# A change to a kernel

A Trainium2 kernel in raw Bass. Each change is traced through the code before it is run; then its result is given, and at the end why.

## The inputs

From the reference program:

~~~python
kernel_name = 'mk_cond_resid_d4_seqx_r8_055f47'
~~~

The reference program's inputs, by name, type and shape:

~~~text
x: float32 [8, 128, 512]
itok_B_2_6: int32 [8]
itok_B_1_7: int32 [8]
itok_B_0_23: int32 [8]
itok_Bx16_0_63: int32 [8, 16]
itok_B_207_1644: int32 [8]
L0_cond_W_gate: float32 [1376, 512]
L0_cond_W_up: float32 [1376, 512]
L0_cond_W_down: float32 [512, 1376]
L0_cond_A_gate: float32 [1, 16, 16, 512]
L0_cond_B_gate: float32 [1, 16, 1376, 16]
L0_cond_A_up: float32 [1, 16, 16, 512]
L0_cond_B_up: float32 [1, 16, 1376, 16]
L0_cond_A_down: float32 [1, 16, 16, 1376]
L0_cond_B_down: float32 [1, 16, 512, 16]
L1_cond_weight: float32 [512, 512]
L1_cond_bias: float32 [512]
L1_cond_lora_a_weights: float32 [8, 16, 512]
L1_cond_lora_b_weights: float32 [8, 512, 16]
L1_cond_scaling_factors: float32 [8]
L2_cond_W: float32 [512, 512]
L2_cond_b: float32 [512]
L2_cond_lora_As: float32 [32, 512, 16]
L2_cond_lora_Bs: float32 [32, 16, 512]
L3_cond_Wq: float32 [4096, 512]
L3_cond_Wk: float32 [1024, 512]
L3_cond_Wv: float32 [1024, 512]
L3_cond_Wo: float32 [512, 4096]
L3_cond_q_norm_w: float32 [128]
L3_cond_k_norm_w: float32 [128]
L3_cond_k_cache: float32 [64, 32, 8, 128]
L3_cond_v_cache: float32 [64, 32, 8, 128]
~~~

## The kernel

This version passes the check below. Parts that the changes do not touch are left out, as marked.

~~~python
from collections import namedtuple
from contextlib import ExitStack
import numpy as np
import concourse.bass as bass
from concourse import mybir
F32 = mybir.dt.float32
F32R = mybir.dt.float32r
I32 = mybir.dt.int32
F16 = mybir.dt.float16
ALU = mybir.AluOpType
ACT = mybir.ActivationFunctionType
AX = mybir.AxisListType
P = 128
B, S, H = 8, 128, 512
KT = H // P
R = 16
# ... lines 17 to 23 left out
D, HQ, HK = 128, 32, 8
REP = HQ // HK
# ... lines 26 to 30 left out
G = 2
NPAIR = HK // G
HP = G * REP
# ... lines 34 to 39 left out
FIRST = 1
ROUND = 1.5 * 2.0 ** 23
NRING = 8
BLOCK = 32
NCHUNK = 3 * KT + HP
PASSES = ((0, 0), (0, 1), (1, 0))
HALF = REP // 2
# ... lines 47 to 53 left out
    def value(self, back=0):
        return self.base + (self.n - back)
def build_program(nc, a):
# ... lines 57 to 61 left out
    with ctx:
# ... lines 63 to 66 left out
        bank = [ctx.enter_context(nc.psum_tensor(f"bank{i}", [P, 512], F32)) for i in range(2)]
# ... lines 68 to 246 left out
        def b_chunk(j):
            i = [j < e for _, e in B_TILES].index(True)
# ... lines 249 to 256 left out
        with nc.Block() as block:
            @block.sync
            def _(sp):
                pages_of, load_keys, load_rope, load_values, load_weights, turn_probs, run_attention = attention.sync(sp)
                def load_x(c):
                    for k in range(KT):
                        sp.dma_start(xT[:, k, half(c)], a["x_in"][:, k, half(c)]).then_inc(s_x[c * KT + k], 16)
# ... lines 264 to 267 left out
                def adapter_of(i, count):
                    held = [sp.alloc_register(f"adapter{i}_{b}") for b in range(B)]
                    sp.load(held, adapters[0:1, i, :])
                    return [sp.snap(r, donate=True, min_val=0, max_val=count - 1) for r in held]
                load_x(0)
                load_x(1)
                sp.wait_ge(s_small, 16)
                own = adapter_of(0, R)
                for b in range(B):
                    sp.dma_start(a_raw[:, b, :], a["a_gate_up"][bass.ds(own[b], 1)].rearrange("o p n -> (o p) n")).then_inc(s_araw, 16)
# ... lines 278 to 283 left out
                for j in range(2, FT):
                    sp.wait_ge(s_wlo0, 2 * (j - 1))
                    load_gate_up(j)
                    if j == 3:
                        for b in range(B):
                            sp.dma_start(ad_raw[:, b, :], a["a_down"][bass.ds(own[b], 1)].rearrange("o p n -> (o p) n")).then_inc(s_adraw, 16)
# ... lines 290 to 295 left out
                own = adapter_of(1, 8)
                sp.wait_ge(s_act, 2 * FT)
                for b in range(B):
                    sp.dma_start(flat(a12_raw[0][:, b], "k r"), a["a1"][bass.ds(own[b], 1)].rearrange("o p n -> (o p) n")).then_inc(s_a12[0], 16)
# ... lines 300 to 302 left out
                own = adapter_of(2, 32)
                for b in range(B):
                    sp.dma_start(flat(a12_raw[1][:, b], "k r"), a["a2"][bass.ds(own[b], 1)].rearrange("o p n -> (o p) n")).then_inc(s_a12[1], 16)
# ... lines 306 to 317 left out
                load_weights(0, 0, 6)
                sp.wait_ge(s_d, 2 * FT)
                load_weights(0, 6, NRING)
                sp.wait_ge(s_grp, 2 * KT)
                load_keys(0, 0, pages)
                load_weights(0, NRING, 3 * KT)
# ... lines 324 to 327 left out
                load_weights(0, 3 * KT, 4 * KT)
# ... lines 329 to 333 left out
                load_weights(0, 4 * KT, NCHUNK)
# ... lines 335 to 349 left out
            def _(pool):
                prepare, low_weights, number_keys, split_keys, clear_bias, run_attention = attention.gpsimd(pool)
# ... lines 352 to 379 left out
                low_weights(0, 0, 1)
                pool.wait_ge(s_tloh, 4)
                low_weights(0, 1, 3)
                pool.wait_ge(s_xl, 3 * KT)
                low_weights(0, 3, 7)
                pool.wait_ge(s_mask, 5)
                low_weights(0, 7, 9)
                pool.wait_ge(s_mask, 6)
                low_weights(0, 9, 11)
                pool.wait_ge(s_xl, 5 * KT)
                number_keys()
                low_weights(0, 11, 3 * KT)
# ... lines 392 to 400 left out
            def _(pe):
# ... lines 402 to 569 left out
            def _(act_e):
# ... lines 571 to 739 left out
            def _(dve):
# ... lines 741 to 1018 left out
def build_attention(nc, a, tensor, sem, bank, wide, tail, ident, seq_f, table, prime, ss, var, rs, nt, first_root, mx, nm, den, rden, rden_rows, q_scale,
# ... lines 1020 to 1028 left out
    w_ring = [place(32768 + i * 2048 if i < 6 else 151552 + (i - 6) * 2048, f"w_ring{i}", [P, H]) for i in range(NRING)]
# ... lines 1030 to 1033 left out
    pr_third = place(145408, "pr_third", [P, HALF, NK])
    pr = [pr_third[:, h, :] for h in range(HALF)] + [place(163840 + h * 2560, f"pr{REP + HALF + h}", [P, NK]) for h in range(HALF)]
    raw0, raw = (place(o, n, [P, REP, NK]) for n, o in (("first_raw", 135168), ("raw", 45056)))
    parts0, parts = ([place(o, f"{n}{i}", [P, 2, HALF, NK], F16) for i, o in enumerate(at)] for n, at in (("first_parts", (110592, 50176)), ("parts", (135168, 140288))))
    turned0 = place(82944, "turned0", [P, 2, HALF * JT, S], F16)
    turned = [[turned0[:, 0], turned0[:, 1]], [place(o, f"turned1_{i}", [P, HALF * JT, S], F16)[:, :, :] for i, o in enumerate((183296, 205824))]]
    turned_third = [place(145408 + i * 2560, f"turned_third{i}", [P, HALF * JT, S], F16)[:, :, :] for i in range(2)]
    spread = place(140288, "spread", [P, G, REP * S])
# ... lines 1042 to 1068 left out
    s_wl = [sem(f"weight_chunk_loaded{i}") for i in range(NRING)]
# ... lines 1070 to 1086 left out
    s_spread = sem("one_over_denominators_spread")
    s_norm = sem("values_normalised")
# ... lines 1089 to 1099 left out
    s_half = sem("probs_first_part_ready")
# ... lines 1101 to 1106 left out
    c_free = [sem(f"chunk_free{i}") for i in range(2)]
# ... lines 1108 to 1112 left out
    def weight_place(i, part):
        if i < KT:
            return wkvT[:, part, i, :]
        if i < 3 * KT:
            return wqT[i // KT - 1][:, part, i % KT, :]
        return woT[part][:, i - 3 * KT, :]
    def chunks_done(pair, count):
        return pair * NCHUNK + count
    def uses(slot):
        return len(range(slot, NCHUNK, NRING))
    def loaded(pair, i):
        return pair * (16 * uses(i % NRING)) + 16 * (i // NRING + 1)
    def room(pair, i):
        return chunks_done(pair, i - NRING + 1) if i >= NRING else chunks_done(pair - 1, i + NRING * (uses(i) - 1) + 1)
    EARLY = {"next": ((0, 1), (2,), (3, 4), (5, 6, 7)), "out": ((), (), (12, 13, 14), (15, 16, 17)), None: ((),) * 4}
    def late(extra, h, first_unit):
        if extra == "next":
            return [h + 8] if h < 4 else []
        if extra == "out" and first_unit:
            return [h + 17] if h < 3 else []
        return [h + 14] if extra == "out" and h in (4, 5) else []
    def chunk_pair(pair, extra):
        return pair + 1 if extra == "next" else pair
    k_pages = a["k_pages"]
# ... lines 1137 to 1143 stand in the diff
        done = min(max(b - THIRDS[0], 0), len(THIRDS)) if isinstance(b, int) else b - THIRDS[0]
        return done + pair * len(THIRDS)
    ROOT_STEPS = 12
    def second_queries_late(pair, b, front, back):
        if front and back and isinstance(b, int) and (b == 0 or pair == 0 and b == 1):
            return pair + 1
        return 0
    def turns(eng, turn):
        def before(n):
            return [n * TURN[i] + FRONT[i] - TURN[i] for i in range(2)]
        turn(0, 0, [0, 0], True, False, False, "out", False, True)
        turn(0, 1, before(1), True, True, False, None, True, True)
        for pair in range(NPAIR):
            if pair:
                turn(pair, 0, before(pair * B), True, True, True, None, True, True)
                turn(pair, 1, before(pair * B + 1), True, True, True, "out", True, True)
# ... lines 1160 to 1166 stand in the diff
    def head(h):
        i = h if h < REP else h + G
        return slice(i, i + 1)
    def gpsimd(pool):
        def prepare():
            for i, primed in enumerate((s_vs, s_pv, s_carry, c_free[0], c_free[1], t_free[0], t_free[1],
                                        s_sfree, s_o, s_yadd, s_rope, s_klo)):
                nc.gpsimd.memset(prime[:, i:i + 1], 0.0).then_inc(primed, FIRST)
            nc.gpsimd.memset(prime[:, 17:18], 0.0).then_inc(s_sfull, HP)
            nc.gpsimd.memset(rden[:, :], 1.0).then_inc(s_keyno, 1)
            nc.gpsimd.memset(tick[:, 1:3], 0.0).then_inc(s_keyno, 1)
            pool.wait_ge(s_keyno, 2)
        def number_keys():
            nc.gpsimd.iota(key_no[:, :], [[1, L]], base=0, channel_multiplier=0,
                           allow_small_or_imprecise_dtypes=True).then_inc(s_keyno, 1)
        def clear_bias():
            nc.gpsimd.memset(bias[:, L:NK], 0.0).then_inc(s_keyno, 1)
        CARRIES = 7
        THIRD_CARRIES = CARRIES + 2
        NCARRY = CARRIES * B + 2 * len(THIRDS)
        def carry(n):
            pool.wait_ge(s_carry, n + FIRST)
            nc.gpsimd.tensor_tensor(tick[:, 2:3], tick[:, 1:2], tick[:, 1:2], ALU.add).then_inc(s_carry, 1)
        def split_keys(u, n):
# ... lines 1191 to 1197 left out
                                    ALU.subtract).then_inc(s_klo, 1)
        def low_weights(pair, first, end):
            for i in range(first, end):
                pool.wait_ge(s_whi, chunks_done(pair, i + 1))
                nc.gpsimd.tensor_tensor(weight_place(i, 1), w_ring[i % NRING][:, :], weight_place(i, 0), ALU.subtract).then_inc(s_wlo, 1)
        def share_room(u, stored):
            if stored:
                pool.wait_ge(s_out, u * 16 - 16)
            nc.gpsimd.tensor_tensor(tick[:, 3:4], tick[:, 1:2], tick[:, 1:2], ALU.add).then_inc(s_yfree, 1)
        def add_share(u, b, n):
            pool.wait_ge(s_yadd, u + 1 + FIRST)
            carry(n)
            nc.gpsimd.dma_start(out[bass.ds(b, 1)].rearrange("o p h -> (o p) h"), y[:, :], accum_op=ALU.add).then_inc(s_out, 16)
        def split_values(u, n, high_too):
            if high_too:
                pool.wait_ge(s_vnew, u + 1)
                pool.wait_ge(s_v, u * (16 * NPP) + 16 * NPP)
                pool.wait_ge(s_pv, u * G + FIRST)
                carry(n)
                nc.gpsimd.tensor_copy(vt[0][:, :, :], v_raw[:, :, :]).then_inc(s_vhi, 1)
                pool.wait_ge(s_vhi, u + 1)
            else:
                pool.wait_ge(s_vhi, u + 1)
                carry(n)
            nc.gpsimd.tensor_tensor(vt[1][:, :, :], v_raw[:, :, :], vt[0][:, :, :], ALU.subtract).then_inc(s_vs, 1)
        def halve(u, before, n, k, first_turn, rest_too):
            pool.wait_ge(s_exp, u * HP + HALF * (k + 1))
            carry(n)
            src, dst = (raw0, parts0) if first_turn else (raw, parts)
            nc.gpsimd.tensor_copy(dst[k][:, 0], src[:, k * HALF:(k + 1) * HALF, :]).then_inc(s_half, 1)
            if rest_too:
                make_rest(u, before, k, first_turn)
        def make_rest(u, before, k, first_turn):
            pool.wait_ge(s_half, u * 2 + before + (k + 1))
            src, dst = (raw0, parts0) if first_turn else (raw, parts)
            nc.gpsimd.tensor_tensor(dst[k][:, 1], src[:, k * HALF:(k + 1) * HALF, :], dst[k][:, 0], ALU.subtract).then_inc(s_rest[k], HALF)
        def halve_third(u, before, n):
            pool.wait_ge(s_exp, u * HP + 3 * HALF)
            for i in range(2):
                pool.wait_ge(s_turned[0][i], (u + before) * 16 + 16)
            carry(n)
            nc.gpsimd.tensor_copy(parts[0][:, 0], pr_third[:, :, :]).then_inc(s_half, 1)
            pool.wait_ge(s_half, u * 2 + before + 3)
            nc.gpsimd.tensor_tensor(parts[0][:, 1], pr_third[:, :, :], parts[0][:, 0], ALU.subtract).then_inc(s_rest[0], HALF)
        def low_turned_third(u, before, n):
            pool.wait_ge(s_turned[0][1], (u + before) * 16 + 32)
            pool.wait_ge(s_pv, u * G + 1 + FIRST)
            carry(n)
            nc.gpsimd.tensor_copy(prT[1][:, 0:HALF].rearrange("p h j q -> p (h j) q"), turned_third[1]).then_inc(s_tl, 1)
        def low_turned(u, before, n, k):
            pool.wait_ge(s_turned[k][1], (u if k else u + before) * 16 + 16)
            if k:
                pool.wait_ge(s_th[0], u + before + 1)
                pool.wait_ge(s_tl, u * 2 + before + 1)
            carry(n)
            nc.gpsimd.tensor_copy(prT[1][:, k * HALF:(k + 1) * HALF].rearrange("p h j q -> p (h j) q"), turned[k][1]).then_inc(s_tl, 1)
        def turn(pair, b, n, share, then_x, extra=None, rest_low=None, left=()):
            u = unit(pair, b)
            before = thirds(pair, b)
            own = chunk_pair(pair, extra)
            first_turn = extra and share is None
            if extra == "next":
                low_weights(own, 0, 2)
            if share is not None and not has_third(b - 1):
                add_share(u - 2, share, n)
                n = n + 1
            if not first_turn:
                pool.wait_ge(s_rope, u * G + G + FIRST)
                split_keys(u, n)
                n = n + 1
            if has_third(b - 1):
                low_turned_third(u - 1, thirds(pair, b - 1), n)
                add_share(u - 2, share, n + 1)
                n = n + 2
            if left:
                low_weights(0, *left)
            if extra == "next":
                low_weights(own, 2, 2 * KT)
            elif extra == "out" and not first_turn:
                low_weights(own, 3 * KT, 4 * KT - 1)
            if first_turn:
                pool.wait_ge(s_grp, 6 * KT)
                clear_bias()
            if not has_third(b - 1):
                share_room(u, share is not None)
            if extra == "out" and not first_turn:
                low_weights(own, 4 * KT - 1, 4 * KT + 1)
            if first_turn:
                rest_low(2)
                rest_low(3)
                pool.wait_ge(s_xl, 6 * KT)
                for i in (4, 7):
# ... lines 1290 to 1296 stand in the diff
                make_rest(u, before, 1, True)
                pool.wait_ge(s_x6, 16)
                pool.wait_ge(s_xs[1], 16 * 2)
                split_values(u, n + 2, False)
            else:
                split_values(u, n, not extra)
                halve(u, before, n + 1, 0, False, extra != "next")
# ... lines 1304 to 1309 stand in the diff
                if extra == "next":
                    pool.wait_ge(s_rest[1], u * HALF + HALF)
                    low_weights(own, 2 * KT, 3 * KT)
                elif extra == "out":
                    low_weights(own, 4 * KT + 1, NCHUNK)
# ... lines 1315 to 1346 stand in the diff
    def sync(sp):
        def pages_of(site, pair, b):
            held = [sp.alloc_register(f"page{site}_{pair}_{j}") for j in range(NPP)]
            sp.load(held, table[0:1, bass.ds(b, 1), :].rearrange("p b j -> p (b j)"))
            return [sp.snap(r, donate=True, min_val=0, max_val=PAGES - 1) for r in held]
        def load_keys(pair, b, pages, first=0, end=NPP):
            sp.wait_ge(s_klo, unit(pair, b) + FIRST)
            for j in range(first, end):
                page = pages[j]
                sp.dma_start(k_raw[:, j, :, :].rearrange("p g s -> p (g s)"),
                             k_pages[pair, bass.ds(page, 1)].rearrange("o d n -> (o d) n")).then_inc(s_k, 16)
        def load_rope(pair, b):
            sp.wait_ge(s_rope, unit(pair, b) * G + FIRST)
            sp.dma_start(rope[:, :, :].rearrange("p i d -> p (i d)"),
                         rope_scratch[bass.ds(b, 1)].rearrange("o p n -> (o p) n")).then_inc(s_ropel, 16)
        def load_values(pair, b, pages, first=0, end=NPP):
            sp.wait_ge(s_vs, unit(pair, b) + FIRST)
            for j in range(first, end):
                page = pages[j]
                i = j % (P // PSIZE)
                sp.dma_start(v_raw[i * PSIZE:(i + 1) * PSIZE, j // (P // PSIZE), :],
                             v_pages[pair, bass.ds(page, 1)].rearrange("o s n -> (o s) n")).then_inc(s_v, 16)
        def load_weights(pair, first, end):
            for i in range(first, end):
                if not isinstance(pair, int) or i >= NRING:
                    sp.wait_ge(s_wlo, room(pair, i))
                chunk = a["pair_weights"][pair * NCHUNK + i] if isinstance(pair, int) else a["pair_weights"][bass.ds(pair * NCHUNK + i, 1)].rearrange("o p n -> (o p) n")
                sp.dma_start(w_ring[i % NRING][:, :], chunk).then_inc(s_wl[i % NRING], 16)
        def turn_part(pair, b, k, i):
            u, before = unit(pair, b), thirds(pair, b)
            first_turn = isinstance(u, int) and u == 0
            src = parts0 if first_turn else parts
# ... lines 1379 to 1381 left out
            if first_turn and (k, i) == (0, 1):
                sp.wait_ge(s_x6, 16)
            if i:
                sp.wait_ge(s_rest[k], (u if k else u + before) * HALF + HALF)
# ... lines 1386 to 1389 left out
        def turn_third(pair, b):
            u, before = unit(pair, b), thirds(pair, b)
            sp.wait_ge(s_rest[0], (u + before) * HALF + 2 * HALF)
            for i in range(2):
                sp.sem_inc(s_seen, 1)
                sp.dma_start_transpose(turned_third[i], parts[0][:, i].rearrange("p h n -> p (h n)")).then_inc(s_turned[0][i], 16)
        def turn_probs(pair, b):
            for k, i in ((0, 0), (0, 1), (1, 0), (1, 1)):
                turn_part(pair, b, k, i)
        def load_unit(site, pair, b):
            pages = pages_of(site, pair, b)
            if has_third(b - 1):
                load_rope(pair, b)
                load_keys(pair, b, pages, 0, NPP - 2)
                turn_part(pair, b - 1, 0, 0)
                load_keys(pair, b, pages, NPP - 2)
                turn_part(pair, b - 1, 0, 1)
                turn_part(pair, b - 1, 1, 0)
                turn_part(pair, b - 1, 1, 1)
                load_values(pair, b, pages, 0, VALUES_FIRST)
                turn_third(pair, b - 1)
                load_values(pair, b, pages, VALUES_FIRST)
            else:
                load_rope(pair, b)
                load_keys(pair, b, pages, 0, KEYS_FIRST)
                turn_probs(pair, b - 1)
                load_keys(pair, b, pages, KEYS_FIRST)
# ... lines 1417 to 1432 stand in the diff
                load_rope(pair + 1, 0)
                load_keys(pair + 1, 0, pages, 0, KEYS_FIRST)
                turn_probs(pair, B - 1)
                load_keys(pair + 1, 0, pages, KEYS_FIRST)
                load_weights(pair + 1, 3 * KT, 4 * KT)
                load_values(pair + 1, 0, pages)
                load_weights(pair + 1, 4 * KT, NCHUNK)
                pages = pages_of(4, pair, 1)
                load_rope(pair + 1, 1)
                load_keys(pair + 1, 1, pages, 0, KEYS_FIRST)
                turn_probs(pair + 1, 0)
                load_keys(pair + 1, 1, pages, KEYS_FIRST)
                load_values(pair + 1, 1, pages)
# ... lines 1446 to 1452 stand in the diff
            sp.dma_start(w_ring[0][:, :], out[B - 1]).then_inc(s_last, 16)
            sp.wait_ge(s_lastadd, 1)
            sp.dma_start(out[B - 1], w_ring[1][:, :]).then_inc(s_laststored, 16)
            sp.wait_ge(s_laststored, 16)
        return pages_of, load_keys, load_rope, load_values, load_weights, turn_probs, run
    def tensor_engine(pe, rest):
        def turn(pair, b, before, front, back, share, extra, projected, ahead):
            n, u, w = unit(pair, b), unit(pair, b - 1), unit(pair, b - 2)
            full = [Count(c, before[i]) for i, c in enumerate(c_full)]
            def begin(i):
                pe.wait_ge(c_free[i], full[i].value() + FIRST)
            before_back, third = thirds(pair, b - 1), back and has_third(b - 1)
            first_turn = isinstance(b, int) and b == 0
            NPROD = KT * len(PASSES)
            AHEAD = [0] + [1 + 3 * h for h in range(HP - 1)] + [2 * NPROD]
            def project(i, w, first=0, count=NPROD, ready=None, x=xTb if back else xh[:, 0]):
                if first == 0:
                    begin(i)
                for step in range(first, first + count):
                    k, (x_part, w_part) = step // 3, PASSES[step % 3]
                    if ready is not None and step % 3 == 0:
                        pe.wait_ge(s_wlo, ready + k + 1)
                    last = nc.tensor.matmul(bank[i][:, :], x[:, x_part, k, :], w[:, w_part, k, :],
# ... lines 1476 to 1479 left out
            def project_ahead(first, end):
                if first == 0 and end:
                    pe.wait_ge(s_xt, n * 16 + 16)
                while first < end:
                    which, step = divmod(first, NPROD)
                    if which and step == 0 and second_queries_late(pair, b, front, back):
                        pe.wait_ge(s_second_root, second_queries_late(pair, b, front, back) * ROOT_STEPS)
                    count = min(end - first, NPROD - step)
                    project(*first_two[which], step, count, chunks_done(pair + 1, which * KT) if extra == "next" else None, xTb)
# ... lines 1489 to 1494 left out
            def probs_of(g, j):
                return [pr[i][:, j * P:(j + 1) * P] for i in range(HALF if third else 0, REP)]
# ... lines 1497 to 1535 left out
            elif front:
# ... lines 1537 to 1543 left out
            shares_first = share and first_turn
            if front and not shares_first:
                project(0, wqT[1], ready=chunks_done(pair, 2 * KT) if first_turn else None)
# ... lines 1547 to 1549 left out
            def output(place, of, h0, m):
# ... lines 1551 to 1555 left out
                for o_part, w_parts in ((0, (0, 1)), (1, (0,))):
                    if g and o_part:
                        pe.wait_ge(s_o, of * G + g + 1 + FIRST)
                    for h in range(h0, h0 + m):
                        if share and front and not o_part and (h == 0 or h > REP):
                            pe.wait_ge(s_wlo, chunks_done(pair, 0) if isinstance(b, int) and b < 2 else chunks_done(pair, 3 * KT + max(h, REP) + 1))
# ... lines 1562 to 1565 left out
            if share:
# ... lines 1567 to 1569 left out
            if front and shares_first:
                project(0, wqT[1], ready=chunks_done(pair, 2 * KT))
            if back and not front:
# ... lines 1573 to 1575 left out
            by_pairs = front and back and not share
            if front:
                pe.wait_ge(s_step, n * NSTEP + TURNED)
                transposes(1, [ra[:, i, :] for i in range(REP)])
            if back:
                pe.wait_ge(s_th[0], u + before_back + 1)
# ... lines 1582 to 1585 left out
                if by_pairs:
                    sums(0, range(JT), (0, 1), 0, 0, HALF)
                    pe.wait_ge(s_tl, u * 2 + before_back + 1)
                    sums(0, range(JT), (0,), 1, 0, HALF)
                    pe.wait_ge(s_th[1], u + 1)
                    sums(0, range(JT), (0, 1), 0, HALF)
                else:
                    highs = sums(0, range(JT), (0, 1), 0)
                low_heads = HALF if by_pairs else 0
                if third:
# ... lines 1596 to 1598 left out
                    pe.wait_ge(s_tl, u * 2 + before_back + 2)
                    sums(0, range(JT), (0,), 1).then_inc(s_pv, 1)
                    probs_wide(1, 1)
                elif front:
                    pe.wait_ge(s_tl, u * 2 + before_back + 2)
                    sums(0, (0, 1), (0,), 1, low_heads)
                    if not share or shares_first:
                        begin(0)
                    probs_wide(1, 0)
                else:
                    highs.then_inc(s_ph, 1)
                    pe.wait_ge(s_tl, u * 2 + before_back + 2)
                    sums(0, range(JT), (0,), 1).then_inc(s_pv, 1)
            if front:
                if not back:
                    rest.fourth_quarter()
                if not third:
                    pe.wait_ge(s_rope, n * G + 2 + FIRST)
                    transposes(0, [ra[:, REP + i, :] for i in range(G)])
            if back and front and not third:
                sums(0, (2, 3), (0,), 1, low_heads)
                probs_wide(1, 1)
            if front:
                transposes(1, [ra[:, REP + G + i, :] for i in range(REP)])
                rotated = full[1].value()
            if back and front:
                if not third:
                    sums(0, (JT - 1,), (0,), 1, low_heads).then_inc(s_pv, 1)
                transposes(0, probs_of(1, JT - 1))
            if third:
                pe.wait_ge(s_yadd, u + FIRST)
                pe.wait_ge(s_th[0], u + before_back + 2)
# ... lines 1631 to 1637 left out
                pe.wait_ge(s_tl, u * 2 + before_back + 3)
# ... lines 1639 to 1646 left out
            if back and not front:
                output(tail[0], u, 0, REP)
                output(tail[0], u, REP, REP).then_inc(s_y, 1)
            if front:
# ... lines 1651 to 1656 left out
                for h in range(HP):
                    if h == REP:
                        pe.wait_ge(c_free[1], rotated + FIRST)
# ... lines 1660 to 1667 left out
        turns(pe, turn)
    def scalar(act):
        ac = nc.scalar
        def high_weights(pair, i):
            act.wait_ge(s_wl[i % NRING], loaded(pair, i))
            ac.copy(weight_place(i, 0), w_ring[i % NRING][:, :]).then_inc(s_whi, 1)
        def turn(pair, b, before, front, back, share, extra, projected, ahead, rest):
            n, u, w = unit(pair, b), unit(pair, b - 1), unit(pair, b - 2)
            full0 = Count(c_full[0], before[0])
            before_front, before_back, third = thirds(pair, b), thirds(pair, b - 1), back and has_third(b - 1)
            first_head = HALF if third else 0
# ... lines 1679 to 1682 left out
            def load_x(b):
                act.dma_start(xTb[:, :, :, :].rearrange("p i k c -> p (i k c)").bitcast(F32),
                              x_scratch[bass.ds(b, 1)].rearrange("o p n -> (o p) n")).then_inc(s_xt, 16)
            def squares(i, h0, m):
# ... lines 1687 to 1693 left out
                last.then_inc(c_free[i], 1)
# ... lines 1695 to 1697 left out
            def high_probs(w):
                act.wait_ge(t_full[w], u + 1)
                if not front:
# ... lines 1701 to 1703 left out
            def high_turned_third():
                act.wait_ge(s_turned[0][0], (u + before_back) * 16 + 32)
                ac.copy(prT[0][:, 0:HALF].rearrange("p h j q -> p (h j) q"), turned_third[0]).then_inc(s_th[0], 1)
            def high_turned(of, before_it, k, first_probs):
                of_part = of if k else of + before_it
                act.wait_ge(s_turned[k][0], of_part * 16 + 16)
                act.wait_ge(s_rest[k], of_part * HALF + HALF)
                if k and first_probs:
                    act.wait_ge(s_turned[k][1], 16)
                ac.copy(prT[0][:, k * HALF:(k + 1) * HALF].rearrange("p h j q -> p (h j) q"), turned[k][0]).then_inc(s_th[k], 1)
            def copy_values(g):
                act.wait_ge(s_norm, u * G + g + 1)
# ... lines 1716 to 1738 left out
            def spread_shares():
                act.wait_ge(s_den, u * (16 * P // BLOCK) + 16 * P // BLOCK)
                act.wait_ge(s_turned[1][1], u * 16 + 16)
                act.dma_start(spread[:, :, :].rearrange("p g n -> p (g n)"),
                              share_scratch.rearrange("(o h) p -> o (h p)", o=1).to_broadcast([P, HP * P])).then_inc(s_spread, 16)
# ... lines 1744 to 1747 left out
                    act.wait_ge(s_vs, n + FIRST)
                    ac.copy(v_raw[:, LT, :], bank[0][:, G * D:2 * G * D]).then_inc(s_vnew, 1)
                else:
                    act.wait_ge(s_rope, n * G + FIRST)
                    ac.copy(qk[:, :, :], bank[0][:, G * D:2 * G * D].rearrange("p (h d) -> p h d", d=D)).then_inc(s_vheld, 1)
                act.wait_ge(s_rope, n * G + FIRST)
                if back:
                    act.wait_ge(s_o, u * G + 1 + FIRST)
                elif not first_unit:
                    act.wait_ge(m_free[0], B // 2)
                ac.copy(qk[:, :, :] if first_unit else keys_in_psum, bank[0][:, 0:G * D].rearrange("p (h d) -> p h d", d=D)).then_inc(s_kc, 1)
                act.wait_ge(s_kc, n + 1)
                squares(0, REP, G)
            def copy_share():
                act.wait_ge(s_yfree, n)
                act.wait_ge(s_y, w + 1)
                ac.copy(y[:, :], tail[1][:, :]).then_inc(s_yadd, 1)
            shares_first = share and front and isinstance(b, int) and b == 0
            if projected:
                full0.n += 1
            elif front:
                new_keys_values(n, True)
                rest.token(2)
            if front:
# ... lines 1772 to 1777 stand in the diff
                    high_turned(u, before_back, 1, True)
                if shares_first:
                    high_turned(u, before_back, 1, False)
                    store_shares()
                    copy_share()
                arrive()
                squares(0, REP + G, REP)
                if not back:
                    act.wait_ge(s_xs[0], 16 * BLK)
                if ahead and not third:
                    load_x((b + 1) % B if isinstance(b, int) else b + 1)
                if not back:
                    for i in range(3 * KT, 4 * KT + 1):
                        high_weights(pair, i)
            if back and not shares_first:
                store_shares()
# ... lines 1794 to 1804 stand in the diff
                if back:
                    act.wait_ge(s_tl, u * 2 + before_back + 2)
# ... lines 1807 to 1814 stand in the diff
            if third:
                high_probs(1)
            if front:
                high(1, 3, qT[:, 1, :], bank[1][:, :])
            if back:
                if not third:
                    high_probs(1)
                act.wait_ge(c_full[0], before[0] + (4 if front else 1))
                ac.copy(prT[0][:, first_head:, JT - 1, :], bank[0][:, 0:heads_there * S].rearrange("p (h q) -> p h q", h=heads_there)).then_inc(s_phi, 1)
                early(3)
                copy_values(0)
            if front and back and extra:
                high_values()
            if back and not front:
                copy_values(1)
            if not back:
                rest.updated()
            if front:
                for h in range(HP):
# ... lines 1834 to 1840 stand in the diff
                    if not back and h == REP:
                        for i in range(2):
                            act.wait_ge(m_full[i], B // 2)
                        act.wait_ge(s_xl, 6 * KT)
                        high_values()
# ... lines 1846 to 1852 stand in the diff
                act.wait_ge(s_x5, 16)
        def first_rope():
            ac.copy(rope[:, :, :], rope_all[:, 0].rearrange("p i j d -> p (i j) d")).then_inc(s_ropel, 16)
        def run(rest):
            turns(act, lambda *args: turn(*args, rest))
        return high_weights, first_rope, run
    def vector(dve, rest):
        v = nc.vector
        half = D // 2
        def turn(pair, b, before, front, back, share, extra, projected, ahead):
            n, u = unit(pair, b), unit(pair, b - 1)
            before_front, third = thirds(pair, b), back and has_third(b - 1)
            first_head = HALF if third else 0
            heads_there = REP - first_head
            full1 = Count(c_full[1], before[1])
            at = Count(s_step, n * NSTEP)
            def then(ins):
                at.inc(ins)
                dve.wait_ge(s_step, at.value())
            def arrive():
                full1.n += 1
                dve.wait_ge(c_full[1], full1.value())
            if back:
                spare = wide[1][:, 0:(REP + G) * D].rearrange("p (h d) -> p h d", d=D)
# ... lines 1877 to 1879 left out
            late = second_queries_late(pair, b, front, back)
            at_second = Count(s_second_root, late * ROOT_STEPS - ROOT_STEPS) if late else None
# ... lines 1882 to 1900 left out
            def first_root_of(heads):
                for _ in inverse_root(heads, (x_[:, heads], root[:, heads]), then):
                    pass
            second = slice(REP + G, NH)
            second_root = inverse_root(second, [bank[1][:, i * REP:(i + 1) * REP] for i in range(2)], then_second)
# ... lines 1906 to 1918 left out
            def low_probs(w):
                if not front or third:
# ... lines 1921 to 1925 left out
            def low_new():
                dve.wait_ge(s_phi, u * 3 + 3)
                v.tensor_tensor(prT[1][:, first_head:, JT - 1, :], bank[0][:, 0:heads_there * S].rearrange("p (h q) -> p h q", h=heads_there),
                                prT[0][:, first_head:, JT - 1, :], ALU.subtract).then_inc(c_free[0], 1)
            def rest_of(h):
                dve.wait_ge(s_half, n * 2 + before_front + (h // HALF + 1))
                of, whole = (parts, raw) if back else (parts0, raw0)
                first, second = (of[h // HALF][:, i, h % HALF, :] for i in range(2))
                v.tensor_tensor(second, whole[:, h, :], first, ALU.subtract).then_inc(s_rest[h // HALF], 1)
            def halves(t):
                return t.rearrange("p (c k) -> p c k", c=2)
            def low(nth, i, dst, src, high_part):
                dve.wait_ge(s_high, n * NHIGH + nth)
                v.tensor_tensor(dst, src, high_part, ALU.subtract).then_inc(c_free[i], 1)
# ... lines 1940 to 1955 left out
            def normalise(g):
                dve.wait_ge(s_pv, u * G + g + 1 + FIRST)
                dve.wait_ge(s_spread, u * 16 + 16)
                v.tensor_tensor(tail[g][:, :], tail[g][:, :], spread[:, g, :], ALU.mult).then_inc(s_norm, 1)
# ... lines 1960 to 1962 left out
            if front:
# ... lines 1964 to 1969 left out
            else:
                dve.wait_ge(c_free[0], before[0] + 2 + FIRST)
                rotate(REP + G, REP, ((REP + G, REP, 0, second_q),)).then_inc(s_rope, 1)
            if front:
                if late:
                    dve.wait_ge(c_free[0], before[0] + 1 + FIRST)
                    dve.wait_ge(c_free[1], before[1] + 1 + FIRST)
                    first_root_of(slice(0, REP + G))
                else:
                    dve.wait_ge(c_free[0], before[0] + 2 + FIRST)
# ... lines 1980 to 1982 left out
                if late:
                    dve.wait_ge(c_free[0], before[0] + 2 + FIRST)
# ... lines 1985 to 1991 left out
                    rest.update(3)
                if not back:
                    mask_keys()
                    dve.wait_ge(s_keyno, 4)
            if back:
                low_probs(0)
            if third:
                low_probs(1)
            if front:
                low(3, 1, qT_low[:, 1, :], bank[1][:, :], qT[:, 1, :])
            if back:
                if not third:
                    low_probs(1)
                low_new()
                if front:
                    mask_keys()
                normalise(0)
                if not front:
                    low_values(0)
                    normalise(1)
                    low_values(1)
                    dve.wait_ge(s_last, 16)
                    dve.wait_ge(s_y, u + 1)
# ... lines 2015 to 2027 stand in the diff
                        low_values(1)
                    if not back and h < 2:
# ... lines 2030 to 2038 stand in the diff
                    if back and not ahead and h == HP - 1:
                        for i in range(HALF, REP):
                            rest_of(i)
                assert at.n == NSTEP, at.n
        dve.wait_ge(s_keyno, 3)
        turns(dve, turn)
    return Attention(sync, gpsimd, tensor_engine, scalar, vector)
_NAMES = ["itok_Bx16_0_63", "itok_B_207_1644",
          "L1_cond_bias", "L1_cond_scaling_factors", "L2_cond_b",
          "L3_cond_q_norm_w",
          "L3_cond_k_norm_w"]
def laid_out(inputs):
    def get(name):
        return np.asarray(inputs[name])
    def features(w):
        w = np.pad(w, [(0, 0)] * (w.ndim - 1) + [(0, FP - F)])
        return w
    arrays = {n: get(n) for n in _NAMES}
    arrays["adapter_numbers"] = np.concatenate([get(n) for n in ("itok_B_2_6", "itok_B_1_7", "itok_B_0_23")])
    arrays["x_in"] = get("x").reshape(NT, KT, P).transpose(2, 1, 0)
    gate, up = (features(get(f"L0_cond_{n}").T).reshape(KT, P, FT, P).transpose(2, 1, 0, 3) for n in ("W_gate", "W_up"))
    arrays["w_gate_up"] = np.stack([gate, up], axis=2)
    arrays["w_down"] = features(get("L0_cond_W_down")).T.reshape(FT, P, H)
# ... lines 2062 to 2075 left out
    arrays["k_pages"] = get("L3_cond_k_cache").reshape(PAGES, PSIZE, NPAIR, G, D).transpose(2, 0, 4, 3, 1).reshape(NPAIR, PAGES, D, G * PSIZE)
    arrays["v_pages"] = get("L3_cond_v_cache").reshape(PAGES, PSIZE, NPAIR, G * D).transpose(2, 0, 1, 3).reshape(NPAIR, PAGES, PSIZE, G * D)
    pairs = []
    for pair in range(NPAIR):
# ... lines 2080 to 2096 left out
~~~

## The check

Each version is built for the chip and then run in the instruction-level simulator with its race detector on. The run must end, and the outputs must be finite and agree with the reference within bounds. A version can fail by a data race, a semaphore race, a deadlock, NaN or inf, wrong values, a read of memory that it has not written, or a refusal by the build. The simulator fills memory that was never written with NaN and refuses most reads of bytes that still belong to an earlier tile.

## Change 1, to the kernel above

~~~diff
--- before.py
+++ after.py
@@ -1137,7 +1137,7 @@
     v_pages = a["v_pages"]
     def unit(pair, b):
         return pair * B + b
-    THIRDS = range(2, 6)
+    THIRDS = range(2, 7)
     def has_third(b):
         return b in THIRDS if isinstance(b, int) else True
     def thirds(pair, b):
@@ -1160,7 +1160,6 @@
             turn(pair, 2, before(pair * B + 2), True, True, True, None, True, True)
             with eng.Fori(0, len(THIRDS) - 1) as last:
                 turn(pair, last + 3, before(last + (pair * B + 3)), True, True, True, None, True, True)
-            turn(pair, 6, before(pair * B + 6), True, True, True, None, True, True)
             more = pair + 1 < NPAIR
             turn(pair, B - 1, before(pair * B + B - 1), True, True, True, "next" if more else None, True, more)
         turn(NPAIR, 0, before(NPAIR * B), False, True, True, None, False, False)
@@ -1290,7 +1289,7 @@
                     nc.gpsimd.dma_start(x_scratch[i], xh[:, i].rearrange("p i k c -> p (i k c)").bitcast(F32)).then_inc(s_xs[1], 16)
                 pool.wait_ge(s_init[0], 16 * BLK)
                 pool.wait_ge(s_step, u * NSTEP + MASKED)
-                halve(u, before, n, 0, True, False)
+                halve(u, before, n, 0, True, True)
                 for i in range(2):
                     pool.wait_ge(m_full[i], B // 2)
                 halve(u, before, n + 1, 1, True, False)
@@ -1304,6 +1303,8 @@
                 if has_third(b - 1):
                     share_room(u, True)
                 halve(u, before, n + 2, 1, False, then_x is not None and extra != "next")
+                if left:
+                    low_weights(own, left[1], NCHUNK)
                 if has_third(b):
                     halve_third(u, before, n + 3)
                     n = n + 1
@@ -1315,32 +1316,30 @@
             low_turned(u, before, n + 3, 0)
             low_turned(u, before, n + 4, 1)
             if first_turn:
-                low_weights(own, 3 * KT, 4 * KT)
+                low_weights(own, 3 * KT, LEFT[0])
                 pool.wait_ge(s_init[1], 16 * BLK)
-                low_weights(own, 4 * KT, LEFT[0])
-        LEFT = (NCHUNK - 2, NCHUNK)
+        LEFT = (4 * KT - 1, NCHUNK - 2)
         MASKED = NSTEP
         def run(rest_low):
             turn(0, 0, 1, None, 1, "out", rest_low)
             turn(0, 1, 6, None, 2, left=LEFT)
             BEGUN = 12
             LOOP = BEGUN + CARRIES + 1
-            SIXTH = LOOP + THIRD_CARRIES * (len(THIRDS) - 1)
-            SEVENTH = SIXTH + CARRIES + 1
+            SEVENTH = LOOP + THIRD_CARRIES * (len(THIRDS) - 1)
+            AFTER = SEVENTH + CARRIES + 1
             def middle(pair):
                 turn(pair, 2, pair * NCARRY + BEGUN, 0, 3)
                 with pool.Fori(0, len(THIRDS) - 1) as b:
                     turn(pair, b + 3, b * THIRD_CARRIES + (pair * NCARRY + LOOP), b + 1, b + 4)
-                turn(pair, 6, pair * NCARRY + SIXTH, 4, 7)
             with pool.Fori(0, NPAIR - 1) as pair:
                 middle(pair)
                 turn(pair, B - 1, pair * NCARRY + SEVENTH, B - 3, 0, "next")
-                turn(pair + 1, 0, pair * NCARRY + (SEVENTH + CARRIES), B - 2, 1)
-                turn(pair + 1, 1, pair * NCARRY + (SEVENTH + 2 * CARRIES), B - 1, 2, "out")
+                turn(pair + 1, 0, pair * NCARRY + AFTER, B - 2, 1)
+                turn(pair + 1, 1, pair * NCARRY + (AFTER + CARRIES), B - 1, 2, "out")
             pair = NPAIR - 1
             middle(pair)
             turn(pair, B - 1, pair * NCARRY + SEVENTH, B - 3, None)
-            n = pair * NCARRY + (SEVENTH + CARRIES)
+            n = pair * NCARRY + AFTER
             add_share(NPAIR * B - 2, B - 2, n)
             pool.wait_ge(s_out, 16 * (NPAIR * B - 1))
         return prepare, low_weights, number_keys, split_keys, clear_bias, run
@@ -1417,16 +1416,19 @@
                 load_values(pair, b, pages)
         KEYS_FIRST = 11
         VALUES_FIRST = 7
+        WEIGHTS_FIRST = 5
         def run():
             for pair in range(NPAIR - 1):
                 load_unit(7, pair, 2)
-                with sp.Fori(0, len(THIRDS)) as b:
+                with sp.Fori(0, len(THIRDS) - 1) as b:
                     load_unit(2, pair, b + 3)
                 pages = pages_of(6, pair, B - 1)
                 load_keys(pair, B - 1, pages)
                 load_rope(pair, B - 1)
                 turn_probs(pair, B - 2)
-                load_weights(pair + 1, 0, NRING)
+                load_weights(pair + 1, 0, WEIGHTS_FIRST)
+                turn_third(pair, B - 2)
+                load_weights(pair + 1, WEIGHTS_FIRST, NRING)
                 load_values(pair, B - 1, pages)
                 load_weights(pair + 1, NRING, 3 * KT)
                 pages = pages_of(3, pair, 0)
@@ -1446,7 +1448,6 @@
             load_unit(8, NPAIR - 1, 2)
             with sp.Fori(0, len(THIRDS)) as b:
                 load_unit(5, NPAIR - 1, b + 3)
-            load_unit(9, NPAIR - 1, B - 1)
             turn_probs(NPAIR - 1, B - 1)
             sp.wait_ge(s_wlo, chunks_done(NPAIR, 0))
             sp.wait_ge(s_out, 16 * (NPAIR - 1) * B)
@@ -1772,6 +1773,8 @@
                 act.wait_ge(s_q0, n + 1)
                 squares(1, 0, REP)
                 if back and not share:
+                    high_turned(u, before_back, 0, True)
+                if back and not share:
                     act.wait_ge(s_vheld, 1)
                     act.wait_ge(s_vs, n + FIRST)
                     ac.copy(v_raw[:, LT, :], qk[:, :, :].rearrange("p h d -> p (h d)")).then_inc(s_vnew, 1)
@@ -1794,11 +1797,12 @@
                 if share or not front:
                     high_turned(u, before_back, 1, False)
                 if third and ahead:
-                    load_x(b + 1)
+                    load_x((b + 1) % B if isinstance(b, int) else b + 1)
             early(0)
             if share and not shares_first:
                 copy_share()
-            if back and not third:
+            spread_late = front and (third or not share)
+            if back and not spread_late:
                 spread_shares()
             early(1)
             if front:
@@ -1807,8 +1811,9 @@
                 high(1, 2, qT[:, 0, :], bank[1][:, :])
                 early(2)
                 high(0, 3, kT[:, :, L:NK], bank[0][:, 0:G * S].rearrange("p (g c) -> p g c", g=G))
+            if back and spread_late:
+                spread_shares()
             if third:
-                spread_shares()
                 high_turned_third()
             if back:
                 high_probs(0)
@@ -1834,7 +1839,7 @@
                     for i in late(extra, h, not back):
                         high_weights(chunk_pair(pair, extra), i)
                     exponential(h)
-                    if back and h == 0:
+                    if back and h == (REP if second_queries_late(pair, b, front, back) else 0):
                         copy_values(1)
                     if not back and h in (1, 3):
                         rest.token(h + 3)
@@ -1846,7 +1851,8 @@
                     if ahead and h == REP + 1:
                         full0.n = (TURN if back else FRONT)[0]
                         new_keys_values(n + 1)
-                high_turned(n, before_front, 0, not back)
+                if back:
+                    high_turned(n, before_front, 0, False)
             if not back:
                 act.wait_ge(s_x6, 16)
                 act.wait_ge(s_xs[1], 16 * 2)
@@ -2015,13 +2021,14 @@
                     v.tensor_tensor(w_ring[1][:, :], tail[0][:, :], w_ring[0][:, :], ALU.add).then_inc(s_lastadd, 1)
             if front:
                 for h in range(HP):
+                    if late and h == 0:
+                        dve.wait_ge(c_free[1], before[1] + 3 + FIRST)
                     mask_max(h)
-                    if back and h == 0:
+                    if back and h == (3 if late else 0):
                         normalise(1)
-                    if late and h < 4:
-                        if h == 0:
-                            dve.wait_ge(c_free[1], before[1] + 3 + FIRST)
-                        next(second_root, None)
+                    if late:
+                        for _ in range((1, 1, 2)[h] if h < 3 else 0):
+                            next(second_root, None)
                     if back and h == (5 if late else 1):
                         low_values(0)
                     if back and h == (6 if late else 3):
@@ -2030,9 +2037,6 @@
                         rest.low_x(h)
                     if not back and h in (2, 4):
                         rest.token(h + 3)
-                    if not back and h == HALF + 1:
-                        for i in range(HALF):
-                            rest_of(i)
                     if extra == "next" and h == REP + 1:
                         for i in range(REP):
                             rest_of(i)
~~~

### Trace

1. Hunks in order.
- `THIRDS` becomes `range(2, 7)`; this alters `has_third`, `thirds` and every count built on them.
- `turns` loses its separate turn 6; `Fori(0, 4)` now runs b = 3..6.
- GpSimd's first `halve(..., True, True)` makes the rest of `parts0[0]` and raises `s_rest[0]`.
- A `left` block adds late `low_weights`, and `LEFT` becomes (15, 18).
- The carry constants are rewritten with `SEVENTH` and `AFTER`.
- SP gets `WEIGHTS_FIRST`, an explicit `turn_third(pair, B - 2)`, and loses `load_unit(9, ...)`.
- ScalarE moves the first unit's `high_turned(.., 0, ..)` into turn (0,1), wraps `load_x`, and moves `spread_shares` and `copy_values(1)`.
- VectorE moves the `c_free[1]` wait, `normalise(1)` and the root steps, and drops two `rest_of` calls.

2. Do the carry numbers still form one sequence? Turn (0,0) uses 1..5 and turn (0,1) uses 6..11, so `BEGUN = 12`. Turn 2 uses `add_share` 12, keys 13, values 14, halves 15 and 16, third 17, low 18 and 19. `LOOP` is 12+7+1 = 20. Turns 3..6 use nine each: 20..28, 29..37, 38..46, 47..55. `SEVENTH` is 20+9*4 = 56. Turn 7 uses keys 56, third 57, share 58, values 59, halves 60 and 61, low 62 and 63. `AFTER` is 64. The next pair's turn 0 uses 64..70 and turn 1 uses 71..77. `NCARRY` is 56+10 = 66, and 66+12 = 78, the next `BEGUN`. The sequence is unbroken.

3. Do all engines visit the same units? SP's earlier pairs load unit 2, then 3..6, then 7 explicitly. The explicit part has `turn_probs` and `turn_third` for unit 6. The last pair's `Fori(0, len(THIRDS))` runs b+3 = 3..7, and the symbolic `has_third(b - 1)` gives True, right for 7 because 6 is in the range. The removed `load_unit(9, ...)` is covered.

4. Can turn 7, now a third turn with `extra == "next"`, deadlock? ScalarE runs `early(0..2)`, which needs chunks 0..4, before `high_turned_third()`. SP loads `0, WEIGHTS_FIRST` = 0..4 before `turn_third`, then 5..7, which are first needed at `early(3)`, after the third. `turn_third` needs `s_rest[0]` from turn 6's `halve_third`, which depends on nothing in turn 7.
On GpSimd, `low_weights(own, 0, 2)` needs only `early(0)`, and `low_turned_third` comes before `low_weights(own, 2, 2 * KT)`. TensorE's wait for `s_tl, u * 2 + before_back + 3` can therefore be met. `load_x((b + 1) % B ...)` gives unit 0 for b = 7. No cycle appears.

5. First unit: is `s_rest[0]` still raised once? `make_rest` adds HALF = 2 after waiting for `s_half` 1, while the removed VectorE loop had added 1 twice, so the total is 2. GpSimd's `low_turned(u, ..., 1)` waits for `s_th[0]` at 1, which now comes from ScalarE in turn (0,1) after `squares(1, 0, REP)`. That point needs `s_q0` from projections with early weights, whose low parts precede turn 0. The tail of GpSimd's turn 0 is not needed there, as far as the printed lines show. What else lives at 113152, the second part of `parts0[0]`, is in omitted lines.

6. Weights of pair 0: turn 0 does 12..14, turn 1 does `low_weights(0, 15, 18)`, then `low_weights(own, 18, 20)`. `NCHUNK` is 20, so each chunk is done once, in order.

7. `spread_shares` late in turn (0,1): `spread` starts at 140288, inside `first_raw` (135168..145408). Is raw0 finished? ScalarE waits for `s_turned[1][1]` at 16. SP issues that transpose after `turn_part` (0,1), which waited for `s_rest[0]`, and after its own wait for `s_rest[1]`. Both halves of raw0 have been read by then. `normalise(0)` waits for `s_spread`, and the ScalarE copies ahead of the spread do not need normalised values. This one holds.

8. When may `spread` be overwritten? `parts[1]` is placed at 140288 with 2*2*640*2 = 5120 bytes, so it ends at 145408. `spread` is 140288..144384, and `spread[:, 1, :]` is 142336..144384. `halve(..., k=1)` writes `parts[1][:, 0]`, 140288..142848, and `make_rest` writes 142848..145408. Both overlap what `normalise(1)` reads.
The writer waits for `s_exp, u * HP + HALF * (k + 1)`, that is u*8+4: heads 0..3 exponentiated.

9. Does this order the read of `spread[:, 1, :]` before the write? Before the change, VectorE ran `mask_max(0)`, `normalise(1)`, `mask_max(1)` and onward. Exponential 3 needs the maximum of head 3, so the read preceded it in VectorE's order. In late turns it is now `mask_max(3)` and then, under `h == (3 if late else 0)`, `normalise(1)`. Once `mask_max(3)` has signalled, exponential 3 can run and GpSimd may start `halve` k = 1, with `normalise(1)` still behind `mask_max(3)`.

10. Does another wait close it? ScalarE waits for `s_norm` in `copy_values(1)`, now at h == REP = 4, after `exponential(4)`, so it orders nothing for exponential 3. Previously it stood after `exponential(0)`. On GpSimd, `split_values` waits for `s_vnew`, `s_v` and `s_pv`; `s_pv` shows that TensorE wrote `tail[1]`, not that VectorE multiplied it. `carry(n)` is raised by GpSimd itself. `share_room` waits for `s_out`. None passes through `s_norm`.
The bodies of `mask_max` and `exponential` are left out. Only an unseen wait of exponential 3 on something later than `mask_max(3)` could close the gap.

11. Which turns? `second_queries_late` is nonzero for (0,1) and for (pair, 0) with pair above 0. All run `halve` k = 1 on `parts[1]`. In turn (0,1), `spread` is written before the head loop and its second half is still to be read at h = 3. The overlap starts with 142336..142848 from the first copy.

12. Other VectorE edits: root steps (1, 1, 2) total four, as before. The `c_free[1]` wait for before+3 precedes `mask_max(0)`; VectorE's `low(3, 1, ...)` is an earlier contributor, so it is not a self-block. `low_values(1)` at h = 6 follows `copy_values(1)` at h = 4. These fit.

13. Weighing: counts, weights and the extra third turn close. The open fault is `normalise(1)` reading `spread` on VectorE against GpSimd's write of `parts[1]`, first possible in turn (0,1). On timing the read would usually win, so values would stay right, but no printed wait orders the two. The forecast is a data race, with the unseen bodies of `mask_max` and `exponential` as the main doubt.

Verdict before the run: it fails with a data race (chance of passing: 40 in 100).

### Result

The version failed with a data race.

~~~text
RaceCondition: Single-core race (core 0)
WRITE(parts1) without proper synchronization with prior op READ(spread) which is DVE instruction #376, but this WRITE is only synchronized with DVE instructions through #375.
Prior Instruction I-13797 : DVE TensorTensor wait:S[one_over_denominators_spread]>=16 out=[dt.float32@tail1_set:[[512, 128], [1, 512]]] in=[dt.float32@tail1_set:[[512, 128], [1, 512]], dt.float32@spread_set+512:[[1024, 128], [1, 512]]] op=AluOpType.mult  update:S[values_normalised]++1
Current Instruction I-3569 :  PL TensorCopy out=[dt.float16@parts1_set:[[2560, 128], [1, 1280]]] in=[dt.float32@raw_set+1280:[[2560, 128], [1, 1280]]]  update:S[probs_first_part_ready]++1
~~~

## Trying a fix

Step 9 found this: READ(spread) at +512 is `normalise(1)`, DVE #376, and the Pool's WRITE(parts1) is `halve` with k = 1, ordered only through #375, likely `mask_max(3)`'s last instruction. The read must precede `mask_max(3)` in VectorE's order; h == 2 is the latest such place.

~~~diff
--- before.py
+++ after.py
@@ -2025,5 +2025,5 @@
                         dve.wait_ge(c_free[1], before[1] + 3 + FIRST)
                     mask_max(h)
-                    if back and h == (3 if late else 0):
+                    if back and h == (2 if late else 0):
                         normalise(1)
                     if late:
~~~

With `normalise(1)` at h == 2, the signal of `mask_max(3)` that exponential 3 appears to need comes after the read, so `s_exp` at u*8+4 covers it in every late turn. `copy_values(1)` at h == REP still follows, and no count changes. An earlier wait for `s_pv` should not block, since it stood at h == 0 before the change. The remaining risk is a second fault hidden behind this one, such as the new early write in `parts0[0]`. Chance of passing: 77 in 100.

The patched version passed the check.

The run confirms the reordering cures the race in the simulator; the patched version was not run on a chip. It adds no wait and gives up only one head of the change's delay of `normalise(1)`. "The read must precede `mask_max(3)`" is too strong: a Pool wait on `s_norm` before the k = 1 copy would order it too. "Likely" and "appears to need" were guesses at the left-out `mask_max` and `exponential`.

## Why change 1 failed

The deciding rule comes from the message: a write must be synchronized with the earlier read of its bytes. In the passing kernel `normalise(1)` stood after `mask_max(0)`, so the wait for four exponentials covered it. The Trainium skill's architecture page calls unsynced concurrent access to one memory a real hazard, so a chip is exposed too. Whether the write ever wins there is not run.

The trace in hindsight. The forecast was right. Steps 8 to 11 decided it, with the 142336..142848 overlap and the missing `s_norm` wait. Step 4 leaves out one link: `halve_third` also waits for `s_turned[0][i]`, raised by `turn_probs(pair, B - 2)`, which SP issues after unit 7's `load_keys` and `load_rope`. The printed waits of those loads, on `s_klo` and `s_rope`, ask only for counts that unit 6 completes, so no cycle shows there. Step 10's "`share_room` waits for `s_out`" does not hold in turn (0,1), where `share` is None and it waits for nothing. Steps 9 and 10 rested on the left-out `mask_max` and `exponential`, step 5 on left-out projections. The failing run settles the first doubt; the patched version's pass leaves no deadlock, and no fault from the early write in `parts0[0]`, found in simulation.

To carry over. When a read is moved later on its engine past the instruction whose signal ordered a reuse of its bytes, recompute which instruction the reusing engine's wait now covers, including buffers that share those addresses under another name.
